# A change to a kernel

A Trainium2 kernel in raw Bass. Each change is traced through the code before it is run; then its result is given, and at the end why.

## The inputs

From the reference program:

~~~python
kernel_name = 'mk_adaln_attn_ffn_d2_seqx_r8_f1a274'
~~~

The reference program's inputs, by name, type and shape:

~~~text
x: float32 [4, 256, 256]
fside_BxSxS_0: float32 [4, 256, 256]
cond_512: float32 [4, 64]
L0_cond_w: float32 [256]
L0_cond_u: float32 [256]
L0_attn_Wq: float32 [256, 256]
L0_attn_Wk: float32 [256, 256]
L0_attn_Wv: float32 [256, 256]
L0_attn_Wo: float32 [256, 256]
L0_cond2_w: float32 [256]
L0_cond2_u: float32 [256]
L0_ffn_w1: float32 [1024, 256]
L0_ffn_g1: float32 [256]
L0_ffn_w2: float32 [1024, 256]
L0_ffn_g2: float32 [256]
L0_ffn_w3: float32 [256, 1024]
L0_ffn_g3: float32 [1024]
L1_cond_w: float32 [256]
L1_cond_u: float32 [256]
L1_attn_in_proj_w: float32 [1344, 256]
L1_attn_conv_w: float32 [768, 4]
L1_attn_conv_b: float32 [768]
L1_attn_dt_bias: float32 [64]
L1_attn_A_log: float32 [64]
L1_attn_D: float32 [64]
L1_attn_norm_w: float32 [512]
L1_attn_out_proj_w: float32 [256, 512]
L1_cond2_w: float32 [256]
L1_cond2_u: float32 [256]
L1_ffn_w_gate: float32 [8, 256]
L1_ffn_w1: float32 [8, 704, 256]
L1_ffn_w2: float32 [8, 256, 704]
L1_ffn_w3: float32 [8, 704, 256]
~~~

## The kernel

This version passes the check below. Parts that the changes do not touch are left out, as marked.

~~~python
import concourse.bass as bass
from concourse import mybir
from contextlib import ExitStack
from math import exp
P = 128
B, T, D = 4, 256, 256
N = B * T
CT = D // P
NT = N // P
HALF = 512
NCH = N // HALF
NH, HD = 16, 16
VW = 2 * HD
G4 = NH // 4
H = 1024
# ... lines 16 to 30 left out
E30 = exp(30.0)
MAGIC = 1.5 * 2.0 ** 23
def build(nc, a, arow, ypair, out):
# ... lines 34 to 40 left out
    with ExitStack() as ctx:
        def sb(name, shape, dt=F):
            return ctx.enter_context(nc.sbuf_tensor(name, shape, dt))
        def sem(name):
            return ctx.enter_context(nc.semaphore(name))
# ... lines 46 to 48 left out
        K = 1024
# ... lines 50 to 54 left out
        R = sb("R", [P, 4, NCH, CT * HALF])
# ... lines 56 to 67 left out
        wu = sb("wu", [P, 4, 2, CT])
# ... lines 69 to 83 left out
        cb = sb("cb", [P, B])
        ew = sb("ewx", [P, 4, CT])
        dec, omd, dq, rdq = (sb(n, [P, 4, CT, B]) for n in ("dec", "omd", "dq", "rdq"))
# ... lines 87 to 94 left out
        magic, half, mhalf = (sb(n, [P, 1]) for n in ("magic", "half", "mhalf"))
        ss3, msq3, root3, rms3, peak3, den3, oscale3, iscale3 = \
            (sb(n, [P, NT]) for n in ("ss3", "msq3", "root3", "rms3", "peak3", "den3", "oscale3", "iscale3"))
        def halves(o):
            return arena[:, o * K:(o + 2) * K].rearrange("p (a n) -> p a n", a=CT)
        fT, fc, ek, ekv = halves(0), halves(2), halves(4), halves(6)
        sums = [arena[:, w:w + K] for w in range(8 * K, 12 * K, K)]
        ekq, ekvq = arena[:, 12 * K:13 * K], sb("ekvq", [P, N])
# ... lines 103 to 108 stand in the diff
        zT = [arena[:, 17 * K + 512 * i:17 * K + 512 * (i + 1)] for i in range(2)]
        vv = arena[:, 18 * K:22 * K].rearrange("p (i h d) -> p i h d", i=NT, h=NH)
        pr = [arena[:, (22 + i) * K:(23 + i) * K].rearrange("p (j s) -> p j s", j=4) for i in range(2)]
# ... lines 112 to 118 left out
        gb = arena[:, 0:H]
        diagg = arena[:, K:K + 2 * CT * P].rearrange("p (a l n) -> p a l n", a=CT, l=2)
        FO = K + 2 * CT * P
        def ffn(k, words=K):
            return arena[:, FO + k:FO + k + words]
        def two(o, n):
            return [ffn(o + n * i, n) for i in range(2)]
        sqf = [ffn(c * K).rearrange("p (a n) -> p a n", a=CT) for c in range(2)]
        yq = [ffn((2 + l) * K).rearrange("p (a n) -> p a n", a=CT) for l in range(2)]
        xqT = [ffn((4 + l) * K).bitcast(BF).rearrange("p (a n) -> p a n", a=CT) for l in range(2)]
        hh, sw = two(6 * K, K), two(8 * K, 512)
        sq3 = ffn(9 * K)
        z3 = [ffn((10 + i) * K) for i in range(4)]
# ... lines 132 to 135 left out
        sg = R[:, 0:2].rearrange("p m c n -> p (m c n)").rearrange("p (i n) -> p i n", i=NT)
# ... lines 137 to 194 left out
        top = dmats[1][:, 512:512 + NT * NE].rearrange("p (i e) -> p i e", i=NT)
        tix = sb("tix", [P, NT, NE], U32)
        tixf = dmats[1][:, 576:576 + NT * NE].rearrange("p (i e) -> p i e", i=NT)
        oh = dmats[1][:, 384:384 + 2 * NT * NE].rearrange("p (s i e) -> p s i e", s=2, i=NT)
        mb = sb("mb", [P, NT, NE], BF)
        pick = dmats[1][:, 256:256 + 2 * NT * NE].rearrange("p (s i e) -> p s i e", s=2, i=NT)
# ... lines 201 to 206 left out
        here = dmats[0][:, 0:2 * NT * BLK].rearrange("p (s i b) -> p s i b", s=2, i=NT)
# ... lines 208 to 210 left out
        ble = dmats[1][:, 0:BLK * NE].rearrange("p (b e) -> p b e", b=BLK)
# ... lines 212 to 216 left out
        gid = sb("gid", [P, BLK], U32)
        PS = ctx.enter_context(nc.psum_tensor("PS", [P, 8, HALF], F))
# ... lines 219 to 225 stand in the diff
        ld_y = [sem(f"ld_y{i}") for i in range(4)]
        st_row = sem("st_row")
        st_y = sem("st_y")
        st_out = sem("st_out")
        NAMES = """dve_self act_self pool_self pe_cond act_cond dve_fmin act_euk dve_fc dve_den act_guess dve_R dve_scan
            act_wabs act_ek pe_wsum dve_winv act_tanh dve_tern act_exw act_atanh dve_ln act_sg dve_A pe_q pe_k pe_v
            act_q dve_k dve_v pe_sc dve_max act_exp pe_pt act_pt pe_z dve_zn pe_wo dve_x pe_at act_atok dve_xq pe_h
            act_sw dve_h act_ss3 pool_z3 dve_scale3 act_y3 dve_hq pe_hqt pe_o act_o pe_ot pe_gate act_gate pe_xbc
# ... lines 234 to 242 stand in the diff
            def done(ins, name=own):
                count[name] = count.get(name, 0) + 1
                ins.then_inc(S[name], 1)
                eng.wait_ge(S[name], count[name])
# ... lines 247 to 251 left out
        def _(sp):
            def load(dst, src, group):
                sp.dma_start(dst, src).then_inc(ld[group], 16)
            load(fT, a["fT"], "f")
            load(wu[:], a["wu"], "small")
            load(condT[:], a["condT"], "small")
            load(ones[:], a["ones"], "small")
            load(notfirst[:], a["notfirst"], "small")
            load(xT[:], a["xT"], "x")
            for w, n in enumerate(("w1T", "w2T", "w3T")):
                load(R[:, 1 + w].rearrange("p c n -> p (c n)"), a[n], "ffn")
            for n, m in (("ident", ident), ("negmask", negmaskf), ("ugt", ugt), ("tri", tri),
                         ("step", step), ("iota", iota)):
                load(m[:], a[n], "const")
            load(wqkv, a["wqkv"], "attn")
            load(wo, a["wo"], "attn")
            load(hmask[:], a["hmask"], "attn")
            for n, m in (("inproj", inproj), ("outproj", outproj), ("convw", convw), ("convb", convb), ("dtb", dtb),
                         ("alog", alog), ("dskip", dskip), ("normw", normw), ("wgate", wgate), ("gtf", gtf), ("lef", lef),
                         ("cmask", cmask)):
# ... lines 272 to 281 stand in the diff
                    .then_inc(st_row, 16)
            sp.wait_ge(S["pe_op"], NT)
            sp.wait_ge(S["dve_tab"], 1)
            for b in range(BLK):
                r = b % RING
                if b >= RING:
                    sp.wait_ge(S["pe_y"], b - RING + 1)
                if b == 1:
                    sp.wait_ge(ld_xin[0], 16)
                e = sp.value_load(tab[0:1, b:b + 1], min_val=0, max_val=NE - 1)
                we = a["moe"][bass.ds(e, 1), :, :].rearrange("e p n -> (e p) n")
                sp.dma_start(ring[:, r, 0:CT * UPW], we[:, 0:CT * UPW]).then_inc(ld_ring[r], 16)
                sp.dma_start(ring[:, r, CT * UPW:EW], we[:, CT * UPW:EW]).then_inc(ld_dn[r], 16)
            sp.wait_ge(st_y, 16 * BLK)
            for q in range(4):
                sp.dma_start(y01[:, 0, 2 * q:2 * q + 2, :], rows_of(0, q)).then_inc(ld_y[q], 16)
            for i in range(0, NT, 2):
                sp.wait_ge(S["dve_out"], i // 2 + 1)
                sp.dma_start(out[P * i:P * (i + 2), :].rearrange("(i p) n -> p i n", p=P), xtok[:, i:i + 2, :])\
                    .then_inc(st_out, 16)
            sp.wait_ge(st_out, 16 * NT // 2)
        @block.gpsimd
        def _(pool):
            done = chained(pool, "pool_self")
            pool.memset(vv[:, :, :, HD:VW], 0.0).then_inc(S["pool_pad"], 1)
            done(pool.memset(half[:], 0.5))
            done(pool.memset(mhalf[:], -0.5))
            pool.wait_ge(ld["gb"], 32)
            pool.wait_ge(ld["const"], 6 * 16)
            for ct in range(CT):
                for l in range(2):
                    last = pool.tensor_scalar(diagg[:, ct, l, :], ident[:], gcol[:, ct, l:l + 1], None, ALU.mult)
            last.then_inc(S["pool_diag"], 1)
            def roots(c):
                t = slice(4 * c, 4 * c + 4)
                pool.wait_ge(S["dve_msq"], c + 1)
                pool.tensor_tensor(root[:, t], msq[:, t], half[:].broadcast_to([P, 4]), ALU.pow).then_inc(S["pool_root"], 1)
# ... lines 319 to 325 stand in the diff
            def weighted(i):
                pool.wait_ge(S["dve_h"], 2 * i + 2)
                if i >= 4:
                    pool.wait_ge(S["act_y3"], i - 3)
                pool.tensor_tensor(z3[i % 4], hh[i % 2], gb, ALU.mult).then_inc(S["pool_z3"], 1)
            def roots3(p):
# ... lines 332 to 344 stand in the diff
            out_scales(1)
            for i in range(NT):
# ... lines 347 to 353 left out
            def steps(i):
                if i >= 2:
                    pool.wait_ge(S["pe_seg"], 4 * (i - 1))
                pool.tensor_tensor(stp[i % 2], dA[:, i, :].unsqueeze(2).broadcast_to([P, SH, Q]),
                                   step[:].unsqueeze(1).broadcast_to([P, SH, Q]), ALU.mult).then_inc(S["pool_stp"], 1)
            def masked_decay(i, half):
                pool.wait_ge(S["act_seg"], 4 * i + 2 * half + 2)
                pool.wait_ge(S["dve_tok"], i + 1)
                part = lm[i % 2][:, 32 * half:32 * half + 32, :]
                pool.tensor_tensor(part, part, gm[i % 2].unsqueeze(1).broadcast_to([P, 32, Q]), ALU.mult).then_inc(S["pool_m"], 1)
# ... lines 364 to 370 stand in the diff
            steps(1)
            masked_decay(0, 0)
# ... lines 373 to 394 left out
        def _(act):
# ... lines 396 to 402 left out
            act.wait_ge(ld["small"], 64)
            done(sc.activation(ew[:], wu[:, :, 0, :], ACT.Exp))
            sc.activation(ew[:], ew[:], ACT.Exp, scale=-1.0).then_inc(S["act_exw"], 1)
            def decay(i):
                m, c = divmod(i, 2)
                act.wait_ge(S["dve_dec"], 1)
                if i >= 2:
                    act.wait_ge(S["dve_scan"], 2 * (i - 1))
                for n in range(4):
                    ct, b = divmod(n, 2)
                    sc.activation(dmats[i % 2][:, n * T:(n + 1) * T], notfirst[:], ACT.Copy,
                                  scale=dec[:, m, ct, 2 * c + b:2 * c + b + 1]).then_inc(S["act_decay"], 1)
# ... lines 415 to 421 stand in the diff
                if i:
                    act.wait_ge(S["dve_scan"], 2 * i - 1 + w)
                for n in range(4):
                    ct, b = divmod(n, 2)
                    sc.activation(dst[:, n * T:(n + 1) * T], src[:, c, n * T:(n + 1) * T], ACT.Copy,
                                  scale=dq[:, m, ct, 2 * c + b:2 * c + b + 1]).then_inc(S[name], 1)
            for ct in range(CT):
                act.wait_ge(S["dve_fmin"], ct + 1)
                sc.activation(ek[:, ct, :], ek[:, ct, :], ACT.Exp).then_inc(S["act_ek"], 1)
                if ct == 0:
                    scaled_inputs(0, 0)
                decay(ct)
                if ct == 0:
                    scaled_inputs(0, 1)
            def bonus(i):
                m, c = divmod(i, 2)
                if i:
                    act.wait_ge(S["dve_num"], i)
                for ct in range(CT):
                    cols = slice(ct * HALF, (ct + 1) * HALF)
                    sc.activation(sums[0][:, cols], fT[:, c, cols], ACT.Exp, bias=wu[:, m, 1, ct:ct + 1])\
                        .then_inc(S["act_euk"], 1)
            def reciprocal_guess(i):
                db, df = sums[3], sums[2]
                act.wait_ge(S["dve_den"], i + 1)
                done(sc.activation(db, df, ACT.Relu, bias=tiny[:, 0:1]))
                done(sc.activation(db, db, ACT.Ln, bias=tiny[:, 1:2]))
                sc.activation(db, db, ACT.Exp, scale=-1.0).then_inc(S["act_guess"], 1)
            bonus(0)
            scaled_inputs(1, 0)
            reciprocal_guess(0)
            act.wait_ge(ld["ffn"], 48)
            for w in range(3):
                done(sc.activation(A[:].rearrange("p a n -> p (a n)"), R[:, 1 + w].rearrange("p c n -> p (c n)"), ACT.Abs,
                                   accum_out=wabs[:, w:w + 1]), "act_wabs")
            def sigmoid_x(m, c):
                act.wait_ge(ld["x"], 16)
# ... lines 459 to 465 left out
            for w in range(3):
                wv = R[:, 1 + w].rearrange("p c n -> p (c n)")
                sc.activation(wv, wv, ACT.Tanh, scale=winv[:, w:w + 1]).then_inc(S["act_tanh"], 1)
            sc.preload_act_table_set(LN_EXP)
            act.wait_ge(S["dve_ln"], 1)
            sc.activation(wat[:], wtmp[:], ACT.Ln).then_inc(S["act_atanh"], 1)
            bonus(1)
            scaled_inputs(1, 1)
            act.wait_ge(ld["attn"], 48)
            def queries(c):
                for mt in range(CT):
                    act.wait_ge(S["pe_q"], CT * c + mt + 1)
                    for e in range(2):
                        sc.activation(qT[e][:, c, mt, :], bank(mt), ACT.Copy, scale=hmask[:, e:e + 1]).then_inc(S["act_q"], 1)
            def pt_copy(u):
# ... lines 481 to 485 left out
                sc.activation(pt[u // 16][u % 2][:, 0:n], PSB[:, 4 * HALF:4 * HALF + n], ACT.Copy).then_inc(S["act_pt"], 1)
            def turned_sums(p):
                act.wait_ge(S["pe_r"], p + 1)
                sc.activation(rT[:, p % 2, :], PS[:, 6 + p % 2, 256:512], ACT.Copy).then_inc(S["act_rT"], 1)
            def weigh(u):
# ... lines 491 to 495 left out
                for j in range(4):
                    sc.activation(pr[u % 2][:, j, 0:n], PS[:, 2 * (u % 2) + j // 2, (j % 2) * 256:(j % 2) * 256 + n],
                                  ACT.Exp, bias=nmx[:, u % 2, j:j + 1],
# ... lines 499 to 514 stand in the diff
                    u = 16 * c + w
                    weigh(u)
                    if w:
# ... lines 518 to 524 stand in the diff
                pt_copy(16 * c + 15)
                if c:
                    sigmoid_x(1, 0)
# ... lines 528 to 533 left out
            for c in range(2):
                act.wait_ge(S["dve_A"], 3 + c)
                sc.activation(sqf[c], A[:, :, c * HALF:(c + 1) * HALF], ACT.Square).then_inc(S["act_sq"], 1)
            def silu(i):
                act.wait_ge(S["pool_osc"], i // 4 + 1)
                for k in (2 * i, 2 * i + 1):
# ... lines 540 to 542 left out
                    sc.activation(sw[k % 2], bank(2 * (k % 2)), ACT.Silu, scale=oscale[:, i, 0:1]).then_inc(S["act_sw"], 1)
# ... lines 544 to 546 left out
            def scaled(i):
                act.wait_ge(S["dve_scale3"], i // 2 + 1)
                if i >= 2:
                    act.wait_ge(S["dve_hq"], i - 1)
                sc.activation(y3[i % 2], z3[i % 4], ACT.Identity, scale=iscale3[:, i:i + 1], bias=magic[:])\
# ... lines 552 to 558 stand in the diff
                    .then_inc(S["act_o"], 1)
            for s in range(NT + 6):
                if s < NT:
# ... lines 562 to 573 left out
            act.wait_ge(ld["ssd"], 12 * 16)
            sc.preload_act_table_set(LN_EXP)
            done(sc.activation(anegb[:], alog[:], ACT.Exp), "act_exw")
            for k in range(XT):
                sc.activation(outproj[:, k, :], outproj[:, k, :], ACT.Copy, scale=normw[:, k:k + 1]).then_inc(S["act_opw"], 1)
# ... lines 579 to 581 left out
            done(sc.activation(soft, soft, ACT.Exp, scale=-1.0))
            sc.activation(soft, soft, ACT.Ln, bias=1.0).then_inc(S["act_sp2"], 1)
            def conv_start(n):
                act.wait_ge(S["pe_xbc"], 2 * n + 2)
                k, b = XBC_ORDER[n], XBC_BANK[n]
                done(sc.activation(xc[:, k, :], PSB[:, b * HALF:(b + 2) * HALF], ACT.Identity,
                                   scale=convw[:, k, 3:4], bias=convb[:, k:k + 1]), "act_cv")
            def decay_exp(n):
# ... lines 590 to 598 left out
                sc.activation(dst, src, ACT.Exp).then_inc(S["act_w"], 1)
# ... lines 600 to 617 left out
            def decays(i, q):
# ... lines 619 to 621 left out
                sc.activation(lm[i % 2][:, 16 * q:16 * q + 16, :].rearrange("p h t -> p (h t)"), bank(q % 2), ACT.Exp)\
                    .then_inc(S["act_seg"], 1)
            def state(i, c):
# ... lines 625 to 627 left out
                sc.activation(sst[:, c - 1, :], bank(4 + (c - 1) % 2), ACT.Copy).then_inc(S["act_s"], 1)
            def by_chunk(i):
# ... lines 630 to 632 left out
                for c in range(NC):
                    last = sc.activation(xbd[i % 2][:, :, c, :], xdt[i % 2].rearrange("p (h q) -> p h q", h=SH), ACT.Copy,
                                         scale=cmask[:, c:c + 1])
                last.then_inc(S["act_xbd"], 1)
            def turned(i):
# ... lines 638 to 641 left out
                sc.activation(hgT[i % 2].rearrange("p (l c t) -> p l c t", l=XT, c=NC), src, ACT.Copy)
                sc.activation(sqT[i % 2].rearrange("p (l c t) -> p l c t", l=XT, c=NC), src, ACT.Square).then_inc(S["act_hgt"], 1)
            def inverse_root(i):
                act.wait_ge(S["pe_op"], i + 1)
                if i >= 2:
# ... lines 647 to 655 stand in the diff
                    decays(i + 1, 0)
                    decays(i + 1, 1)
                state(i, 2)
                state(i, 3)
                if i + 1 < NT:
                    decays(i + 1, 2)
# ... lines 662 to 668 stand in the diff
                    inverse_root(i - 1)
                if i == NT - 2:
# ... lines 671 to 675 left out
            def token_rows(c):
                act.wait_ge(S["pe_at"], c + 5)
                sc.activation(rows[:, 4 * c:4 * c + 4, :], PSB[:, (4 + 2 * c) * HALF:(6 + 2 * c) * HALF].rearrange("p (i n) -> p i n", i=4),
                              ACT.Copy).then_inc(S["act_atok"], 1)
            def token_x(c):
                act.wait_ge(S["pe_xtok"], c + 1)
                sc.activation(xtok[:, 4 * c:4 * c + 4, :], PSB[:, (4 + 2 * c) * HALF:(6 + 2 * c) * HALF].rearrange("p (i n) -> p i n", i=4),
                              ACT.Copy).then_inc(S["act_xtok"], 1)
# ... lines 684 to 690 left out
            sc.activation(wt[:, 1, :], delta[:], ACT.Sigmoid, scale=-1.0).then_inc(S["act_xtok"], 1)
            sc.preload_act_table(ACT.Silu)
            def turned_block(b):
# ... lines 694 to 696 left out
                sc.activation(xbT[b % 2].rearrange("p k n -> p (k n)"), bank(6, 256), ACT.Copy).then_inc(S["act_xbt"], 1)
# ... lines 698 to 704 left out
            def result(b):
# ... lines 706 to 708 left out
                sc.activation(yb[b % YB], bank(7, 256), ACT.Copy).then_inc(S["act_y"], 1)
# ... lines 710 to 720 left out
            for i in range(NT):
                if i % 2 == 0:
                    act.wait_ge(ld_y[i // 2], 32)
                sc.activation(yw[:, i, :], y01[:, 1, i, :], ACT.Copy, scale=wt[:, 1, i:i + 1]).then_inc(S["act_yw"], 1)
        @block.vector
        def _(dve):
            done = chained(dve, "dve_self")
            v = nc.vector
            dve.wait_ge(ld["f"], 16)
            for ct in range(CT):
                done(v.tensor_scalar(ek[:, ct, :], fT[:, ct, :], 30.0, None, ALU.min), "dve_fmin")
            dve.wait_ge(S["act_exw"], 1)
            dve.wait_ge(S["act_cond"], 1)
            done(v.tensor_scalar(hf[:], tf[:], 0.5, 0.5, ALU.mult, ALU.add))
            done(v.tensor_scalar(cb[:], tf[:], 0.2, 0.8, ALU.mult, ALU.add))
            done(v.tensor_tensor(dec[:], ew[:].unsqueeze(3).broadcast_to([P, 4, CT, B]),
# ... lines 737 to 743 stand in the diff
            dve.wait_ge(ld["small"], 64)
            def tiles(w):
                return w.rearrange("p (a b t) -> p a b t", a=CT, b=B // NCH)
            def inputs(c):
                bs = slice(c * B // NCH, (c + 1) * B // NCH)
                done(v.tensor_tensor(tiles(fc[:, c, :]), tiles(fT[:, c, :]),
                                     cb[:, bs].unsqueeze(1).unsqueeze(3).broadcast_to([P, CT, B // NCH, T]), ALU.mult))
                dve.wait_ge(S["act_ek"], c + 1)
                done(v.tensor_tensor(ekv[:, c, :], ek[:, c, :], fc[:, c, :], ALU.mult), "dve_fc")
# ... lines 753 to 764 stand in the diff
                                              ALU.mult, ALU.add), "dve_scan")
                if k == 0:
                    dve.wait_ge(S["act_euk"], CT * (i + 1))
                    done(v.scalar_tensor_tensor(df, g, E30, df, ALU.min, ALU.add), "dve_den")
                if k == 3:
                    done(v.scalar_tensor_tensor(g, g, E30, fc[:, c, :], ALU.min, ALU.mult))
                    done(v.tensor_tensor(nf, nf, g, ALU.add), "dve_num")
                if k == 5:
                    dve.wait_ge(S["act_guess"], i + 1)
                    done(v.scalar_tensor_tensor(df, df, 1e-8, db, ALU.max, ALU.mult))
                    done(v.scalar_tensor_tensor(df, df, 2.0, db, ALU.subtract, ALU.mult))
                if k == 6:
                    done(v.scalar_tensor_tensor(R[:, m, c, :], nf, -1.0, df, ALU.mult, ALU.mult), "dve_R")
            def gate(m, c):
                dve.wait_ge(S["act_sg"], 2 * m + c + 1)
                a_ = A[:, :, c * HALF:(c + 1) * HALF]
                done(v.tensor_tensor(a_, a_, R[:, m, c, :].rearrange("p (a n) -> p a n", a=CT), ALU.mult), "dve_A")
            def ternary_scales():
                dve.wait_ge(S["pe_wsum"], 1)
                done(v.tensor_scalar(wsc[:], bank(6, 3), 1.0 / (D * H), None, ALU.mult))
                done(v.tensor_scalar(winv[:], wsc[:], 1e-8, None, ALU.add))
                done(v.reciprocal(winv[:], winv[:]), "dve_winv")
                done(v.tensor_scalar(wtmp[:], wsc[:], -1.0, 1.0, ALU.mult, ALU.add))
                done(v.reciprocal(wtmp[:], wtmp[:]))
                done(v.tensor_scalar(wsc[:], wsc[:], 1.0, None, ALU.add))
# ... lines 790 to 794 left out
            def values(c):
                for i in range(4 * c, 4 * c + 4):
                    dve.wait_ge(S["pe_v"], i + 1)
# ... lines 798 to 805 stand in the diff
            gate(0, 0)
# ... lines 807 to 812 stand in the diff
                                     ALU.add, ALU.subtract), "dve_tern")
            dve.wait_ge(ld["const"], 6 * 16)
# ... lines 815 to 820 left out
            def add_attention(i):
                dve.wait_ge(S["pe_wo"], i + 1)
                sl = xT[:, :, i * P:(i + 1) * P]
                done(v.tensor_tensor(sl, sl, PS[:, 7, 0:256].rearrange("p (a n) -> p a n", a=CT), ALU.add), "dve_x")
            def inverse_sums(p):
                dve.wait_ge(S["act_exp"], 8 * (p + 1))
                done(v.reciprocal(rinv[:, p % 2, :], esum[:, p % 2, :]), "dve_rinv")
            def normalise(p):
                dve.wait_ge(S["act_rT"], p + 1)
                o = 256 * (p % 2)
                done(v.tensor_tensor(zT[p // 2 % 2][:, o:o + 256], PS[:, 6 + p % 2, 0:256], rT[:, p % 2, :], ALU.mult), "dve_zn")
            def maxima(u):
# ... lines 833 to 835 left out
                    dve.wait_ge(S["act_exp"], 4 * (u - 1))
                src = PSB[:, 2 * (u % 2) * HALF:(2 * (u % 2) + 2) * HALF].rearrange("p (j s) -> p j s", j=4)
# ... lines 838 to 849 stand in the diff
                    if w % 2 and w >= 3:
                        inverse_sums(u // 2 - 1)
                    maxima(u)
                    if w % 2 == 0 and w >= 4:
                        normalise(u // 2 - 2)
                    if u in (1, 2, 3):
# ... lines 856 to 862 stand in the diff
                if c == 0:
                    gate_part(16)
# ... lines 865 to 875 left out
            def add_x(psum, mt, ch, name):
                sl = xT[:, mt, ch * HALF:(ch + 1) * HALF]
                done(v.tensor_tensor(sl, sl, psum, ALU.add), name)
            dve.wait_ge(S["act_atanh"], 1)
            done(v.tensor_scalar(wat[:], wat[:], 0.5 / 127.0, None, ALU.mult))
            dve.wait_ge(ld["gb"], 32)
# ... lines 882 to 885 left out
            def peaks(p):
                dve.wait_ge(S["pe_at"], p + 1)
                b = PEAK_BANK[p]
                done(v.tensor_reduce(peak[:, 2 * p:2 * p + 2, :], PS[:, b:b + 2, :].rearrange("p i (l n) -> p i l n", l=2), X,
                                     ALU.max, apply_absolute_value=True), "dve_peak")
            def mean_squares(c):
                dve.wait_ge(S["pe_ss"], c + 1)
                done(v.tensor_scalar(msq[:, 4 * c:4 * c + 4], PS[:, 4 + 3 * c, 0:4], 1.0 / D, 1e-8, ALU.mult, ALU.add), "dve_msq")
            def denominators(c):
                t = slice(4 * c, 4 * c + 4)
                dve.wait_ge(S["pool_root"], c + 1)
                done(v.scalar_tensor_tensor(den[:, t, :], root[:, t].unsqueeze(2).broadcast_to([P, 4, 2]), 1e-4, peak[:, t, :],
                                            ALU.mult, ALU.max), "dve_den")
                done(v.reciprocal(iden[:, t, :], den[:, t, :]), "dve_iden")
            def quantised(c):
                cols = slice(c * HALF, (c + 1) * HALF)
                dve.wait_ge(S["pe_rows"], c + 1)
                for l in range(2):
                    for ct in range(CT):
                        done(v.scalar_tensor_tensor(yq[l][:, ct, :], A[:, ct, cols], g127[:, ct, l:l + 1],
                                                    bank(ROWS_BANK[c] + l), ALU.mult, ALU.mult))
                    done(v.tensor_scalar(xqT[l][:, :, cols], yq[l], MAGIC, MAGIC, ALU.add, ALU.subtract), "dve_xq")
# ... lines 908 to 917 left out
            def add_tok(i):
                dve.wait_ge(S["pe_ot"], i + 1)
                sl = xT[:, :, i * P:(i + 1) * P]
                done(v.tensor_tensor(sl, sl, PS[:, 7, 0:256].rearrange("p (a n) -> p a n", a=2), ALU.add), "dve_x")
            def products(i):
# ... lines 923 to 925 left out
                for k in (2 * i, 2 * i + 1):
                    dve.wait_ge(S["act_sw"], k + 1)
                    done(v.scalar_tensor_tensor(hh[i % 2][:, (k % 2) * HALF:(k % 2 + 1) * HALF], bank(2 * (k % 2) + 1),
                                                oscale[:, i, 1:2], sw[k % 2], ALU.mult, ALU.mult), "dve_h")
            def peaks3(i):
                dve.wait_ge(S["pool_z3"], i + 1)
# ... lines 932 to 938 stand in the diff
            def whole(i):
                dve.wait_ge(S["act_y3"], i + 1)
                if i >= 2:
                    dve.wait_ge(S["pe_hqt"], i - 1)
                done(v.tensor_scalar(hq[i % 2], y3[i % 2], MAGIC, None, ALU.subtract), "dve_hq")
            def turned_hidden(i):
# ... lines 945 to 947 left out
                done(v.tensor_copy(hqT[i % 2], PS[:, 5 + i % 2, :].bitcast(BF).rearrange("p (k n) -> p k n", k=HT)), "dve_hqt")
            dve.wait_ge(S["pool_osc"], 2)
# ... lines 950 to 965 left out
            dve.wait_ge(ld["ssd"], 12 * 16)
# ... lines 967 to 1007 left out
            def gated(i):
# ... lines 1009 to 1014 left out
                done(v.tensor_tensor(u[:, :, 1:, :], yo[:, :, 1:, :],
                                     es[:, 1:, i, :].rearrange("p c h -> p h c").unsqueeze(3).broadcast_to(later), ALU.mult))
                if i % 2 == 0:
                    done(v.tensor_tensor(u[:, :, 1:, :], u[:, :, 1:, :], yd[:, :, 1:, :], ALU.add))
                    done(v.tensor_tensor(h4[:, :, 0, :], yd[:, :, 0, :], g[:, :, 0, :], ALU.mult))
                    done(v.tensor_tensor(h4[:, :, 1:, :], u[:, :, 1:, :], g[:, :, 1:, :], ALU.mult), "dve_hg")
                else:
                    full = [P, 16, NC, SP_]
                    done(v.tensor_tensor(vv4, chunked(bank(5)),
                                         est[:, :, i // 2, :].rearrange("p c h -> p h c").unsqueeze(3).broadcast_to(full), ALU.mult))
                    done(v.tensor_tensor(vt, vt, bank(6), ALU.add))
                    done(v.tensor_tensor(vv4[:, :, 1:, :], vv4[:, :, 1:, :], u[:, :, 1:, :], ALU.add))
                    done(v.tensor_tensor(h4, vv4, g, ALU.mult), "dve_hg")
            def add_out(i):
                dve.wait_ge(S["act_rs"], i + 1)
                t2 = t1.rearrange("p (a n) -> p a n", a=CT)
                done(v.tensor_tensor(t2, PS[:, 3, 256:512].rearrange("p (a n) -> p a n", a=CT),
# ... lines 1032 to 1047 stand in the diff
            b48 = [P, 4, NE]
            def top_values(c):
                h = slice(4 * c, 4 * c + 4)
# ... lines 1051 to 1054 left out
            def top_two(c):
                h = slice(4 * c, 4 * c + 4)
# ... lines 1057 to 1059 left out
                for s in range(2):
                    done(v.tensor_tensor(oh[:, s, h, :], iota[:].unsqueeze(1).broadcast_to(b48),
                                         tixf[:, h, s:s + 1].broadcast_to(b48), ALU.is_equal))
                done(v.tensor_tensor(delta[:, h], top[:, h, 0], top[:, h, 1], ALU.subtract))
                done(v.tensor_tensor(mb[:, h, :], oh[:, 0, h, :], oh[:, 1, h, :], ALU.add), "dve_mask")
            def places(c):
                h = slice(4 * c, 4 * c + 4)
                dve.wait_ge(ld["route"], 5 * 16)
# ... lines 1068 to 1070 left out
                done(v.tensor_reduce(rnk[:, :, h], pick[:, :, h, :], X, ALU.add))
                done(v.tensor_scalar(quo[:, :, h], rnk[:, :, h], 1.0 / P, -63.5 / P, ALU.mult, ALU.add))
                done(v.tensor_scalar(quo[:, :, h], quo[:, :, h], MAGIC, MAGIC, ALU.add, ALU.subtract))
                done(v.scalar_tensor_tensor(pos[:, :, h], quo[:, :, h], -float(P), rnk[:, :, h], ALU.mult, ALU.add))
                four = [P, 4, P]
                for s in range(2):
                    done(v.tensor_tensor(posoh[:, s, h, :], iop[:].unsqueeze(1).broadcast_to(four),
                                         pos[:, s, h].unsqueeze(2).broadcast_to(four), ALU.is_equal))
# ... lines 1079 to 1131 left out
            for q in range(4):
# ... lines 1133 to 1135 left out
                dve.wait_ge(S["act_yw"], 2 * q + 2)
# ... lines 1137 to 1139 left out
        def _(pe):
# ... lines 1141 to 1147 left out
            pe.wait_ge(ld["small"], 64)
# ... lines 1149 to 1151 left out
            pe.wait_ge(ld["attn"], 48)
            pe.wait_ge(ld["const"], 6 * 16)
# ... lines 1154 to 1168 left out
            def scores(u):
# ... lines 1170 to 1174 left out
                ct, ch, t = g // 2, i // 4, (i % 4) * P
# ... lines 1176 to 1194 left out
            def values(u):
# ... lines 1196 to 1209 left out
                if u % 2:
                    pe.wait_ge(S["dve_rinv"], p + 1)
# ... lines 1212 to 1215 left out
                    last.then_inc(S["pe_r"], 1)
# ... lines 1217 to 1222 left out
            pe.wait_ge(S["pool_pad"], 1)
# ... lines 1224 to 1239 left out
            def turn_in(p):
                pe.wait_ge(S["pool_diag"], 1)
                pe.wait_ge(S["dve_A"], 3 + p // 2)
                if p == 3:
                    pe.wait_ge(S["dve_peak"], 1)
# ... lines 1245 to 1249 left out
            def square_sums(c):
                pe.wait_ge(S["act_sq"], c + 1)
                for i in range(4):
                    last = acc(PS[:, 4 + 3 * c, i:i + 1], [(sqf[c][:, ct, i * P:(i + 1) * P], ones[:, 0:1]) for ct in range(CT)])
                last.then_inc(S["pe_ss"], 1)
            def scale_rows(c):
                pe.wait_ge(S["dve_iden"], c + 1)
                pe.wait_ge(S["dve_peak"], c + 2)
# ... lines 1258 to 1261 left out
                last.then_inc(S["pe_rows"], 1)
# ... lines 1263 to 1272 left out
            def turn_hidden(i):
                pe.wait_ge(S["dve_hq"], i + 1)
                if i >= 2:
                    pe.wait_ge(S["dve_hqt"], i - 1)
# ... lines 1277 to 1280 left out
            def down(i):
                pe.wait_ge(S["dve_hqt"], i + 1)
# ... lines 1283 to 1293 left out
            def steps_in(ch):
                pe.wait_ge(ld["ssd"], 12 * 16)
# ... lines 1296 to 1374 left out
            def tokens(i):
# ... lines 1376 to 1378 left out
                if i >= 3:
                    pe.wait_ge(S["act_hgt"], i - 2)
                    pe.wait_ge(S["dve_x"], X_FFN + i - 2)
                tok = slice(i * P, (i + 1) * P)
# ... lines 1383 to 1410 left out
                acc(bank(4 + (c - 1) % 2), [(btok[i % 2][0:m, :], xw[i % 2][0:m, c - 1, :])], "pe_s")
            def within(i):
# ... lines 1413 to 1419 stand in the diff
                        mm(o[column(l), :, c, :], xc[:, l, chunk_of(i, c)], diag[:, l, :], start=(c == 0), stop=False)
                pe.wait_ge(S["act_xbd"], i + 1)
# ... lines 1422 to 1445 left out
            def output(i):
                pe.wait_ge(S["act_hgt"], i + 1)
# ... lines 1448 to 1566 left out
                if b:
                    down_block(b - 1)
            down_block(BLK - 1)
# ... lines 1570 to 1576 stand in the diff
X_FFN = X_ATT + NT
X_SSD = X_FFN + NT
def arrange(x):
# ... lines 1580 to 1583 left out
    def pv(v):
        return np.ascontiguousarray(v.reshape(-1, P).T)
    def rows(v):
        return np.ascontiguousarray(np.broadcast_to(v, (P,) + v.shape))
    o = {}
    o["xT"] = kt(x["x"].reshape(N, D).T)
    o["fT"] = kt(x["fside_BxSxS_0"].reshape(N, D).T).reshape(P, CT, NCH, HALF).transpose(0, 2, 1, 3).reshape(P, NCH, -1)
    o["condT"] = np.ascontiguousarray(x["cond_512"].T)
    mods = ("L0_cond", "L0_cond2", "L1_cond", "L1_cond2")
    o["wu"] = np.ascontiguousarray(np.stack([np.stack([pv(x[m + "_w"]), pv(x[m + "_u"])], 1) for m in mods], 1))
    o["wqkv"] = np.stack([kt(x["L0_attn_" + n].T) for n in ("Wq", "Wk", "Wv")], 1)
    wo = np.zeros((4, 4, VW, D), f4)
    wo[:, :, 0:HD] = x["L0_attn_Wo"].T.reshape(4, 4, HD, D)
    o["wo"] = wo.reshape(4, P, D).transpose(1, 0, 2)
    o["w1T"] = kt(x["L0_ffn_w1"].T).reshape(P, -1)
    o["w2T"] = kt(x["L0_ffn_w2"].T).reshape(P, -1)
    o["w3T"] = kt(x["L0_ffn_w3"].T).reshape(P, -1)
    o["gb"] = rows(x["L0_ffn_g3"])
    o["gcol"] = np.stack([pv(x["L0_ffn_g1"]), pv(x["L0_ffn_g2"])], 2)
    w = x["L1_attn_in_proj_w"]
    o["inproj"] = kt(w.T)
    o["outproj"] = kt(x["L1_attn_out_proj_w"].T)
# ... lines 1606 to 1658 left out
~~~

## The check

Each version is built for the chip and then run in the instruction-level simulator with its race detector on. The run must end, and the outputs must be finite and agree with the reference within bounds. A version can fail by a data race, a semaphore race, a deadlock, NaN or inf, wrong values, a read of memory that it has not written, or a refusal by the build. The simulator fills memory that was never written with NaN and refuses most reads of bytes that still belong to an earlier tile. The race detector takes semaphore waits and drains, with what follows from them, as order. Queue order serves between TensorE's matmuls and transposes, except in the row-tile case below; on another engine it does not order a compute instruction's write after an earlier compute instruction's read, whatever the distance. It also counts as data races, when nothing orders them, two engines on one PSUM bank and 32-partition quadrant, reads included; two matmuls from different row tiles of one tiling mode into one bank and quadrant; and two Pool instructions in which different Q7 cores both read or both write the same 16 partitions, the cores being counted from each operand's start partition. A wait on an engine's compute instruction covers its earlier compute instructions. Most reads of SBUF or PSUM bytes last written under another tensor's name are refused, padding included.

## Change 1, to the kernel above

~~~diff
--- before.py
+++ after.py
@@ -103,6 +103,14 @@
         tiny = sb("tiny", [P, 2])
         dmats = [sb(f"dmat{i}", [P, N]) for i in range(2)]
         wter = arena[:, 27 * K:30 * K].bitcast(BF).rearrange("p (w n) -> p w n", w=3)
+        uf = [ekvq[:, 512 + T * i:512 + T * (i + 1)] for i in range(2)]
+        uek, ufc, uxe, uxv = [dmats[0][:, T * i:T * (i + 1)] for i in range(4)]
+        ug, unf, udf, udb = [dmats[1][:, T * i:T * (i + 1)] for i in range(4)]
+        def unit(t):
+            c, ct, b = t // 4, t // 2 % 2, t % 2
+            n = 2 * c + b
+            cols = slice(ct * HALF + b * T, ct * HALF + (b + 1) * T)
+            return c, ct, n, cols
         def by_half(o):
             return arena[:, o * K:(o + 2) * K].rearrange("p (c a n) -> p c a n", c=NCH, a=CT)
         qT, kT = [by_half(13), R[:, 0].rearrange("p c (a n) -> p c a n", a=CT)], by_half(15)
@@ -219,7 +227,7 @@
         PSB = PS[:, :, :].rearrange("p b n -> p (b n)")
         def bank(i, n=HALF):
             return PS[:, i, 0:n]
-        ld = {k: sem("ld_" + k) for k in ("x", "f", "const", "small", "ffn", "attn", "ssd", "gb", "route")}
+        ld = {k: sem("ld_" + k) for k in ("x", "f", "const", "small", "ffn", "attn", "ssd", "gb", "route", "unit")}
         ld_ring = [sem(f"ld_ring{i}") for i in range(RING)]
         ld_xin = [sem(f"ld_xin{i}") for i in range(RING)]
         ld_dn = [sem(f"ld_dn{i}") for i in range(RING)]
@@ -234,9 +242,9 @@
             act_cv dve_cv act_xc pe_dt dve_dtx act_sp2 dve_dt pe_tok dve_tok pool_stp pe_seg act_seg pool_m pe_yd
             pe_yo dve_hg act_opw pe_op pe_lg dve_mask pe_rank dve_tab pe_xtok act_xtok pe_xbt act_xbt act_si dve_hb
             pe_y act_y dve_tokv pe_ids dve_gid dve_out pe_up pe_w act_w dve_xdt dve_xw pe_s act_s act_xbd pe_t
-            act_hgt act_rs dve_dec act_decay pool_pad dve_rinv pe_r act_rT dve_num act_ekq act_ekvq act_sq act_yw
-            dve_dq dve_hqt dve_iden dve_msq dve_peak pe_rows pe_ss pool_diag pool_osc pool_osc3 pool_root pool_root3
-            pool_skip""".split()
+            act_hgt act_rs dve_dec act_decay pool_pad dve_rinv pe_r act_rT dve_num act_ekq act_ekvq act_sq act_uguess
+            act_uin act_yw dve_hqt dve_iden dve_msq dve_peak dve_uden dve_umin dve_unum pe_rows pe_ss pool_diag
+            pool_osc pool_root""".split()
         S = {n: sem(n) for n in NAMES}
         def chained(eng, own):
             count = {}
@@ -272,10 +280,16 @@
                 load(m[:], a[n], "ssd")
             for n, m in (("biota", biota), ("iop", iop), ("pcol", pcol), ("padrow", padrow), ("tcol", tcol)):
                 load(m[:], a[n], "route")
-            sp.wait_ge(S["dve_R"], 8)
-            sp.wait_ge(S["act_euk"], 16)
+            sp.wait_ge(S["dve_R"], 6)
+            sp.wait_ge(S["act_euk"], 12)
             load(gb, a["gb"], "gb")
             load(gcol[:], a["gcol"], "gb")
+            sp.wait_ge(S["dve_num"], 6)
+            for t in range(8):
+                c, ct, n, cols = unit(t)
+                if t >= 2:
+                    sp.wait_ge(S["act_uin"], 3 * (t - 1))
+                load(uf[t % 2], a["fT"][:, c, cols], "unit")
             for c in range(2):
                 sp.wait_ge(S["act_atok"], c + 1)
                 sp.dma_start(arow[512 * c:512 * (c + 1), :].rearrange("(i p) n -> p i n", p=P), rows[:, 4 * c:4 * c + 4, :])\
@@ -319,7 +333,7 @@
                 done(pool.tensor_tensor(rms1[:, t], msq[:, t], mhalf[:].broadcast_to([P, 4]), ALU.pow))
             def out_scales(c):
                 t, four = slice(4 * c, 4 * c + 4), [P, 4, 2]
-                pool.wait_ge(S["dve_den"], 8 + c + 1)
+                pool.wait_ge(S["dve_den"], GATES + c + 1)
                 done(pool.tensor_tensor(oscale[:, t, :], den[:, t, :], rms1[:, t].unsqueeze(2).broadcast_to(four), ALU.mult))
                 pool.tensor_tensor(oscale[:, t, :], oscale[:, t, :], wat[:, 0:2].unsqueeze(1).broadcast_to(four), ALU.mult)\
                     .then_inc(S["pool_osc"], 1)
@@ -332,13 +346,13 @@
                 t = slice(2 * p, 2 * p + 2)
                 pool.wait_ge(S["act_ss3"], 2 * p + 2)
                 done(pool.tensor_scalar(msq3[:, t], ss3[:, t], 1.0 / H, 1e-8, ALU.mult, ALU.add))
-                pool.tensor_tensor(root3[:, t], msq3[:, t], half[:].broadcast_to([P, 2]), ALU.pow).then_inc(S["pool_root3"], 1)
+                pool.tensor_tensor(root3[:, t], msq3[:, t], half[:].broadcast_to([P, 2]), ALU.pow).then_inc(S["pool_root"], 1)
                 done(pool.tensor_tensor(rms3[:, t], msq3[:, t], mhalf[:].broadcast_to([P, 2]), ALU.pow))
                 done(pool.tensor_scalar(rms3[:, t], rms3[:, t], wat[:, 2:3], None, ALU.mult))
             def out_scales3(p):
                 t = slice(2 * p, 2 * p + 2)
                 pool.wait_ge(S["dve_scale3"], p + 1)
-                pool.tensor_tensor(oscale3[:, t], den3[:, t], rms3[:, t], ALU.mult).then_inc(S["pool_osc3"], 1)
+                pool.tensor_tensor(oscale3[:, t], den3[:, t], rms3[:, t], ALU.mult).then_inc(S["pool_osc"], 1)
             roots(0)
             roots(1)
             out_scales(0)
@@ -364,7 +378,7 @@
             pool.wait_ge(ld["ssd"], 12 * 16)
             for k in range(XT):
                 last = pool.tensor_scalar(diag[:, k, :], ident[:], dskip[:, k:k + 1], None, ALU.mult)
-            last.then_inc(S["pool_skip"], 1)
+            last.then_inc(S["pool_diag"], 1)
             pool.wait_ge(S["dve_dt"], 1)
             steps(0)
             pool.wait_ge(S["pe_gate"], NT)
@@ -415,7 +429,7 @@
             def scaled_inputs(i, w):
                 m, c = divmod(i, 2)
                 src, dst, name = ((ek, ekq, "act_ekq"), (ekv, ekvq, "act_ekvq"))[w]
-                act.wait_ge(S["dve_dq"], 1)
+                act.wait_ge(S["dve_dec"], 2)
                 act.wait_ge(S["act_ek"], c + 1)
                 if w:
                     act.wait_ge(S["dve_fc"], min(c, i) + 1)
@@ -499,16 +513,17 @@
                                   accum_out=esum[:, u // 2 % 2, 4 * (u % 2) + j:4 * (u % 2) + j + 1]).then_inc(S["act_exp"], 1)
             def gate_part(n):
                 i, k = 1 + n // FRAME, n % FRAME
-                if k == 0 and i < 7:
-                    scaled_inputs(i + 1, 0)
-                if k == 4 and i < 7:
-                    scaled_inputs(i + 1, 1)
                 if k == 1:
                     reciprocal_guess(i)
-                if k == 2 and i < 7:
-                    decay(i + 1)
-                if k == 3 and i < 7:
-                    bonus(i + 1)
+                if i < GATES - 1:
+                    if k == 2:
+                        decay(i + 1)
+                    if k == 3:
+                        scaled_inputs(i + 1, 0)
+                    if k == 4:
+                        bonus(i + 1)
+                    if k == 5:
+                        scaled_inputs(i + 1, 1)
             for c in range(2):
                 queries(c)
                 for w in range(16):
@@ -518,7 +533,7 @@
                         pt_copy(u - 1)
                     if w % 2 and w >= 3:
                         turned_sums(u // 2 - 1)
-                    if u + 4 * c < 7 * FRAME:
+                    if u + 4 * c < (GATES - 1) * FRAME:
                         gate_part(u + 4 * c)
                 if c:
                     sc.preload_act_table(ACT.Sigmoid)
@@ -552,7 +567,7 @@
                     .then_inc(S["act_y3"], 1)
             def out_rows(i):
                 act.wait_ge(S["pe_o"], i + 1)
-                act.wait_ge(S["pool_osc3"], i // 2 + 1)
+                act.wait_ge(S["pool_osc"], i // 2 + 3)
                 if i >= 2:
                     act.wait_ge(S["pe_ot"], i - 1)
                 sc.activation(otok[i % 2], bank(4, D), ACT.Copy, scale=oscale3[:, i:i + 1])\
@@ -647,9 +662,24 @@
                     act.wait_ge(S["dve_x"], X_FFN + i - 1)
                 done(sc.activation(rsb[i % 2], bank(3, P), ACT.Ln, scale=1.0 / DIN, bias=eps5[:]))
                 sc.activation(rsb[i % 2], rsb[i % 2], ACT.Exp, scale=-0.5).then_inc(S["act_rs"], 1)
+            def unit_inputs(t):
+                c, ct, n, cols = unit(t)
+                act.wait_ge(S["dve_umin"], t + 1)
+                if t:
+                    act.wait_ge(S["dve_unum"], t)
+                done(sc.activation(uek, uek, ACT.Exp))
+                sc.activation(uxe, uek, ACT.Copy, scale=dq[:, 3, ct, n:n + 1]).then_inc(S["act_uin"], 1)
+                sc.activation(ufc, uf[t % 2], ACT.Copy, scale=cb[:, n:n + 1]).then_inc(S["act_uin"], 1)
+                sc.activation(ug, uf[t % 2], ACT.Exp, bias=wu[:, 3, 1, ct:ct + 1]).then_inc(S["act_uin"], 1)
+            def unit_guess(t):
+                act.wait_ge(S["dve_uden"], t + 1)
+                done(sc.activation(udb, udf, ACT.Relu, bias=tiny[:, 0:1]))
+                done(sc.activation(udb, udb, ACT.Ln, bias=tiny[:, 1:2]))
+                sc.activation(udb, udb, ACT.Exp, scale=-1.0).then_inc(S["act_uguess"], 1)
             for q in range(4):
                 decays(0, q)
             by_chunk(0)
+            unit_inputs(0)
             for i in range(NT):
                 state(i, 1)
                 if i + 1 < NT:
@@ -662,7 +692,9 @@
                     decays(i + 1, 3)
                 if i % 2 == 0:
                     state(i, 4)
+                unit_guess(i)
                 if i + 1 < NT:
+                    unit_inputs(i + 1)
                     by_chunk(i + 1)
                 if i:
                     turned(i - 1)
@@ -737,7 +769,7 @@
                                  hf[:].unsqueeze(1).unsqueeze(1).broadcast_to([P, 4, CT, B]), ALU.mult), "dve_dec")
             done(v.tensor_scalar(omd[:], dec[:], -1.0, 1.0, ALU.mult, ALU.add))
             done(v.scalar_tensor_tensor(dq[:], dec[:], 1.0, omd[:], ALU.add, ALU.mult))
-            done(v.tensor_scalar(dq[:], dq[:], 1e-12, None, ALU.max), "dve_dq")
+            done(v.tensor_scalar(dq[:], dq[:], 1e-12, None, ALU.max), "dve_dec")
             done(v.reciprocal(rdq[:], dq[:]))
             done(v.memset(tiny[:, 0:1], -1e-8))
             done(v.memset(tiny[:, 1:2], 1e-8))
@@ -753,12 +785,13 @@
             def gate_step(i, k):
                 m, c = divmod(i, 2)
                 g, nf, df, db = sums
-                x, y, name = (ekq, df, "act_ekq") if k == 1 else (ekvq[:], nf, "act_ekvq")
                 dmat = dmats[i % 2]
+                x, y, name = (ekq, df, "act_ekq") if k in (1, 7) else (ekvq[:], nf, "act_ekvq")
                 if k in (1, 2):
                     dve.wait_ge(S["act_decay"], 4 * (i + 1))
                     dve.wait_ge(S[name], 4 * (i + 1))
                     done(v.tensor_tensor_scan(y, dmat[:, 0:N], x, 0.0, ALU.mult, ALU.add))
+                if k in (7, 8):
                     ends = y.rearrange("p (a b t) -> p a b t", a=CT, b=2)[:, :, :, T - 1]
                     done(v.tensor_tensor(ends, ends, rdq[:, m, :, 2 * c:2 * c + 2], ALU.mult))
                     done(v.tensor_tensor_scan(y[:, 0:N - 1][:, ::-1], dmat[:, 1:N][:, ::-1], y[:, 0:N - 1][:, ::-1], y[:, N - 1:N],
@@ -798,8 +831,10 @@
                     done(v.tensor_copy(vv[:, i, :, 0:HD], bank(4 + i % 4, D).rearrange("p (h d) -> p h d", h=NH)), "dve_v")
             inputs(0)
             gate_step(0, 1)
+            gate_step(0, 7)
             gate_step(0, 0)
             gate_step(0, 2)
+            gate_step(0, 8)
             gate_step(0, 3)
             gate_step(0, 5)
             gate_step(0, 6)
@@ -807,6 +842,7 @@
             ternary_scales()
             inputs(1)
             gate_step(1, 1)
+            gate_step(1, 7)
             def ternary(w):
                 dve.wait_ge(S["act_tanh"], w + 1)
                 done(v.tensor_scalar(wter[:, w, :], R[:, 1 + w].rearrange("p c n -> p (c n)"), MAGIC, MAGIC,
@@ -838,12 +874,12 @@
                 done(v.tensor_reduce(nmx[:, u % 2, :], src[:, :, 0:P * (tt + 1)], X, ALU.max, negate=True), "dve_max")
             def gate_part(n):
                 i, k = 1 + n // FRAME, n % FRAME
-                for part in ((0,), (2,), (3,), (5, 6), ())[k]:
+                for part in ((0,), (2,), (8,), (3,), (5, 6), (), ())[k]:
                     gate_step(i, part)
-                if n == 3:
+                if n == 4:
                     gate(0, 1)
-                if k == 4 and i < 7:
-                    gate_step(i + 1, 1)
+                if k >= 5 and i < GATES - 1:
+                    gate_step(i + 1, 1 if k == 5 else 7)
             for c in range(2):
                 for w in range(16):
                     u = 16 * c + w
@@ -856,7 +892,7 @@
                         ternary(u - 1)
                     if w % 4 == 0 and w >= 8:
                         add_attention(u // 4 - 2)
-                    if u + 4 * c < 7 * FRAME:
+                    if u + 4 * c < (GATES - 1) * FRAME:
                         gate_part(u + 4 * c)
                 inverse_sums(8 * c + 7)
                 normalise(8 * c + 6)
@@ -932,7 +968,7 @@
                 done(v.tensor_reduce(peak3[:, i:i + 1], z3[i % 4], X, ALU.max, apply_absolute_value=True))
             def scales3(p):
                 t = slice(2 * p, 2 * p + 2)
-                dve.wait_ge(S["pool_root3"], p + 1)
+                dve.wait_ge(S["pool_root"], p + 3)
                 done(v.scalar_tensor_tensor(den3[:, t], root3[:, t], 1e-4, peak3[:, t], ALU.mult, ALU.max))
                 done(v.reciprocal(iscale3[:, t], den3[:, t]))
                 done(v.tensor_scalar(iscale3[:, t], iscale3[:, t], 127.0, None, ALU.mult), "dve_scale3")
@@ -1032,16 +1068,47 @@
                                      rsb[i % 2].unsqueeze(1).broadcast_to([P, CT, P]), ALU.mult))
                 sl = xT[:, :, i * P:(i + 1) * P]
                 done(v.tensor_tensor(sl, sl, t2, ALU.add), "dve_x")
+            def unit_min(t):
+                dve.wait_ge(ld["unit"], 16 * (t + 1))
+                if t:
+                    dve.wait_ge(S["act_uin"], 3 * t)
+                done(v.tensor_scalar(uek, uf[t % 2], 30.0, None, ALU.min), "dve_umin")
+            def unit_scan(t, x, y):
+                c, ct, n, cols = unit(t)
+                d = dec[:, 3, ct, n:n + 1].broadcast_to([P, T])
+                done(v.tensor_tensor_scan(y, d, x, 0.0, ALU.mult, ALU.add))
+                done(v.tensor_tensor(y[:, T - 1:T], y[:, T - 1:T], rdq[:, 3, ct, n:n + 1], ALU.mult))
+                done(v.tensor_tensor_scan(y[:, 0:T - 1][:, ::-1], d[:, 1:T], y[:, 0:T - 1][:, ::-1], y[:, T - 1:T], ALU.mult, ALU.add))
+            def unit_den(t):
+                dve.wait_ge(S["act_uin"], 3 * (t + 1))
+                unit_scan(t, uxe, udf)
+                done(v.scalar_tensor_tensor(udf, ug, E30, udf, ALU.min, ALU.add), "dve_uden")
+            def unit_num(t):
+                done(v.tensor_tensor(uxv, uxe, ufc, ALU.mult))
+                unit_scan(t, uxv, unf)
+                done(v.scalar_tensor_tensor(ug, ug, E30, ufc, ALU.min, ALU.mult))
+                done(v.tensor_tensor(unf, unf, ug, ALU.add), "dve_unum")
+            def unit_out(t):
+                c, ct, n, cols = unit(t)
+                dve.wait_ge(S["act_uguess"], t + 1)
+                done(v.scalar_tensor_tensor(udf, udf, 1e-8, udb, ALU.max, ALU.mult))
+                done(v.scalar_tensor_tensor(udf, udf, 2.0, udb, ALU.subtract, ALU.mult))
+                done(v.scalar_tensor_tensor(R[:, 3, c, cols], unf, -1.0, udf, ALU.mult, ALU.mult))
+            unit_min(0)
             dve.wait_ge(S["act_xc"], 6)
             front(0)
             dve.wait_ge(S["act_gate"], NT)
             for i in range(NT):
                 if i:
                     gated(i - 1)
+                unit_den(i)
                 if i >= 2:
                     add_out(i - 2)
+                unit_num(i)
                 if i + 1 < NT:
+                    unit_min(i + 1)
                     front(i + 1)
+                unit_out(i)
             gate(3, 0)
             gated(NT - 1)
             add_out(NT - 2)
@@ -1413,7 +1480,7 @@
                 if i:
                     pe.wait_ge(S["dve_hg"], i)
                 else:
-                    pe.wait_ge(S["pool_skip"], 1)
+                    pe.wait_ge(S["pool_diag"], 2)
                 o = bank(6).rearrange("p (h c q) -> p h c q", h=16, c=NC)
                 for c in range(NC):
                     for l in range(XT):
@@ -1570,7 +1637,8 @@
 XBC_BANK = (2, 4, 6, 2, 4, 6)
 XBC_ORDER = (4, 5, 0, 1, 2, 3)
 SBEF = (0, 4, 7, 11, 14, 18, 21, 25)
-FRAME = 5
+FRAME = 7
+GATES = 6
 PEAK_BANK = (0, 2, 5, 0)
 ROWS_BANK = (2, 5)
 X_ATT = NT
~~~

### Trace

1. The diff in order.
- Buffers: `uf` (two 256-word slots in `ekvq[512:1024]`); `uek, ufc, uxe, uxv` in `dmats[0]`; `ug, unf, udf, udb` in `dmats[1]`; helper `unit(t)`.
- `ld` gains `"unit"`. `NAMES` adds `act_uguess, act_uin, dve_uden, dve_umin, dve_unum` and drops `dve_dq, pool_osc3, pool_root3, pool_skip`.
- SP: the `gb` load waits for 6 and 12; eight loads of `fT` pieces into `uf` on `ld["unit"]`.
- Pool: `out_scales` waits `GATES + c + 1`; `roots3`, `out_scales3` and the `diag` loop increment `pool_root`, `pool_osc`, `pool_diag`.
- ACT: `scaled_inputs` waits `dve_dec` 2; `gate_part` is re-framed; `out_rows` waits `i // 2 + 3`; `unit_inputs` and `unit_guess` are new.
- DVE: `dq` signals `dve_dec`; scans split into steps 1/7 and 2/8; unit functions added; `scales3` waits `p + 3`.
- PE: `within` waits `pool_diag` 2. Constants: `FRAME = 7`, `GATES = 6`.

2. Merged semaphores. `pool_root` receives 2 from `roots(0)` and `roots(1)`, then one per `roots3(p)`, so p=0 is 3 and p=3 is 6, matching `p + 3`. `pool_osc` goes 2, then 3 to 6, matching `i // 2 + 3` at i=0 (3) and i=7 (6). `pool_diag` is 1 for `diagg` and 2 for `diag`. `dve_dec` is 1 for `dec` and 2 for `dq`. Each has one incrementing engine whose increments follow program order. These counts agree.

3. Frames. For i=1 at n=0..6, DVE runs steps 0, 2, 8, 3, 5 and 6, then step 1 of gate 2 at n=5 and step 7 at n=6. ACT runs the guess at k=1, `decay(2)` at k=2, `scaled_inputs(2, 0)` at k=3, `bonus(2)` at k=4 and `scaled_inputs(2, 1)` at k=5. Does DVE's step 1 at k=5 wait for something ACT issues later? It needs `act_decay` 12 and `act_ekq` 12, issued at k=2 and k=3. `scaled_inputs(2, 0)` waits `dve_scan` 3, which is step 7 of gate 1, already run. `bonus(2)` needs `dve_num` 2, from step 3 at DVE's k=3. The last n is 34, giving gate 5, k=6; `(GATES - 1) * FRAME` is 35. `dve_den` then stands at 6 after the gates, matching `GATES`.

4. Reused memory for `uf`. SP waits `S["dve_num"], 6` before the first load. Gate 5 reads `ekvq` in step 2, earlier on DVE than the step 3 that brings `dve_num` to 6, and ACT's write of `ekvq` for gate 5 precedes that read through `act_ekvq`. So loads 0 and 1 land in free bytes. The slot reuse for t=2 waits `act_uin` 3, which covers unit 0's ACT reads; `unit_min(0)`'s read precedes them through `dve_umin`. The middle trip t=4 waits 9, and t=7 waits 18, units 0 to 5 complete. The slots are free in each case.

5. Unit buffers on DVE and ACT. `unit_min(t)` rewrites `uek` after `act_uin` 3t. `unit_inputs(t)` rewrites `uxe`, `ufc` and `ug` after `dve_unum` t, which follows DVE's last reads of them. `unit_guess(t)` reads `udf` after `dve_uden` t+1, and DVE rewrites `udf` only after `act_uguess` t+1. `udb` is rewritten after `dve_uden` t+1, which follows `unit_out(t-1)` on DVE. The `dmats` bytes were last read by gates 4 and 5 on DVE with `done` waits. Other uses of `dmats` in omitted lines cannot be checked.

6. Deadlock. ACT's `unit_inputs(0)` needs `dve_umin` 1, issued before `front(0)`. In trip i, `unit_guess(i)` needs `unit_den(i)`, which needs `act_uin` 3(i+1) from the previous ACT trip. `add_out(i - 2)` needs `act_rs` from ACT's trip i-1. `unit_min(i + 1)` needs `act_uin` 3(i+1), already given. No cycle shows in the printed lines.

7. `R[:, 3, c, cols]` held the third FFN weight. `ternary(2)` reads it long before, on DVE itself, and ACT's tanh precedes that. Operands are legal: the scan's data operand is a `[P, 1]` broadcast in SBUF, and no new PSUM access appears.

8. The load semaphore. SP runs `load(uf[t % 2], a["fT"][:, c, cols], "unit")` with `if t >= 2` guarding the wait, so loads 0 and 1 are issued back to back, both adding 16 to one semaphore. DVE's side is `dve.wait_ge(ld["unit"], 16 * (t + 1))`, that is 16 for t=0. Can increments from load 1 meet that 16? Between the two loads SP waits on nothing. The Trainium skill's DMA page states that each of up to 16 engines posts its own +1 and that completion is not FIFO per issuing engine; with two DMAs in flight on one semaphore, a wait can pass before the earlier one has fully landed. Eight engines from load 0 and eight from load 1 already give 16.

9. Does some later wait close it? Load 2 waits `act_uin` 3, which itself follows `unit_min(0)`, so the guard lies downstream of the wait in question. In the middle, unit 3's wait is 64 while load 4 needs only `act_uin` 9, so loads 3 and 4 can also overlap. Only unit 7's wait for 128 is a full total.

10. Comparison with the other printed load waits: `ld["small"]` 64 for four loads, `ld["const"]` 96 for six, `ld["gb"]` 32 for two and `ld["ssd"]` 192 for twelve are whole-group totals. `ld_y` has one semaphore per group and `ld_ring` one per slot. The unit loads alone use a partial count with a second load in flight, so that discipline does not cover them.

11. Weighing. Counts, frames and buffer lifetimes close on the printed lines. The open place is the shared `ld["unit"]` semaphore: the wait for 16 can be met by either of two unordered loads. It holds on every schedule, since SP never separates loads 0 and 1. A data race on `uf[0]` would be its consequence, but the wait itself is what a semaphore check meets first. The forecast is a semaphore race at `unit_min(0)`.

Verdict before the run: it fails with a semaphore race (chance of passing: 6 in 100).

### Result

The version failed with a semaphore race.

~~~text
SemaphoreRace: DVE (I-3192) waits for semaphore $109 ld_unit >= 16, which can be met by SP (I-92) (incremented it to 16) and also by SP (I-93) (incremented it to 32): on hardware the wait may pass after either.
~~~

## Trying a fix

Step 8 found it: `I-92` and `I-93` are loads 0 and 1, both able to meet DVE's `ld_unit >= 16`. Step 9 adds later pairs. Each load needs its predecessor landed; SP's wait for `16 * t` supplies that without another semaphore.

~~~diff
--- before.py
+++ after.py
@@ -290,4 +290,6 @@
                 if t >= 2:
                     sp.wait_ge(S["act_uin"], 3 * (t - 1))
+                if t:
+                    sp.wait_ge(ld["unit"], 16 * t)
                 load(uf[t % 2], a["fT"][:, c, cols], "unit")
             for c in range(2):
~~~

Load t now starts only after all 16 t increments of its predecessors, so its own increments are ordered after everything that the DVE wait for 16 t counted. SP waits only on loads already issued, which need nothing further, so no cycle arises, and two slots remain. The semaphore total is unchanged. The remaining risk is a hidden race on `dmats` or `ekvq` with users in left-out lines, or a late SP store. Chance of passing: 77 in 100.

The patched version passed the check.

The run confirms that the repaired version passes, though it was not run on a chip. The patch cures the fault: load t's increments now follow all of those that the wait for `16 * t` counts. It gives up the overlap of two unit loads in flight, but load t can still run while unit t-1 is computed. Both slots, all eight loads and the rest of the change stay. Each load need not wait for its predecessor in general: one semaphore per slot, as `ld_ring` has, would also do (not run). Load t+2 already waits for an `act_uin` count that follows DVE's wait for load t, so its increments would be ordered after that wait.

## Why change 1 failed

The message says that either load can meet DVE's wait. The Trainium skill's DMA page gives the ground: a load's data is moved by up to 16 engines that finish independently and each post their own increment, so with two loads in flight a count of 16 does not say that load 0 has landed. Load 1's increments were ordered neither after DVE's wait for 16 nor after load 0's increments.

Before the change these units read `fT`, filled by one load with a semaphore of its own, `ld["f"]`, and the wait for 16 was its whole total.

A chip could be harmed: that page reports stale partitions on trn2 with a shared semaphore, so `uf[0]` could be read before it is filled (not run).

The trace in hindsight. The forecast was right, and by the real cause. Step 8 decided it. Step 9 settled that the slot guard for load 2 lies behind the wait in question, and step 10 that the other printed group loads wait for whole totals. Step 9's later overlap, loads 3 and 4 with unit 3's wait, recounts correctly. The message does not name it; the patched version removes it too, since load 4 then waits for 64 on `ld["unit"]`. The passing run settles, for the simulator, the other uses of `dmats` that step 5 left open and the left-out lines that the check for a cycle in step 6 could not cover.

To carry over. When loads for a double buffer share one semaphore and the consumer waits for partial counts, check that load t+1 cannot be issued before load t has fully landed or the wait for load t has passed. A guard on slot reuse alone does not give that.
